# A change to a kernel

A Trainium2 kernel in Tile for eight cores. Each change is traced through the code before it is run; then its result is given, and at the end why.

## The inputs

From the reference program:

~~~python
kernel_name = 'mk_macaron_d2_jaxref_r8_62f761'
~~~

The reference program's inputs, by name, type and shape, before any split over the cores:

~~~text
L0_attn_x: bfloat16 [4, 512, 128]
L0_attn_qkv_w: bfloat16 [3072, 128]
L0_attn_out_w: bfloat16 [128, 1024]
L0_attn_bias_p: bfloat16 [16, 1, 1]
L0_attn_bias_a: bfloat16 [16, 1, 1]
L0_attn_rope_freqs: bfloat16 [32]
L0_ffn_gate_w: bfloat16 [32, 128]
L0_ffn_gate_b: bfloat16 [32]
L0_ffn_w1: bfloat16 [32, 129, 512]
L0_ffn_w2: bfloat16 [32, 513, 128]
L1_attn_Wq: bfloat16 [128, 128]
L1_attn_Wk: bfloat16 [128, 128]
L1_attn_Wv: bfloat16 [128, 128]
L1_attn_Wo: bfloat16 [128, 128]
L1_ffn_w_gate: bfloat16 [352, 128]
L1_ffn_w_up: bfloat16 [352, 128]
L1_ffn_w_down: bfloat16 [128, 352]
~~~

## The kernel

This version passes the check below. Parts that the changes do not touch are left out, as marked.

~~~python
import numpy as np
import concourse.bass as bass
from concourse.replica_groups import get_hbm_peer
from concourse import mybir
BF = mybir.dt.bfloat16
F32 = mybir.dt.float32
FR = mybir.dt.float32r
F16 = mybir.dt.float16
I32 = mybir.dt.int32
A = mybir.AluOpType
AF = mybir.ActivationFunctionType
AX = mybir.AxisListType
G = [list(range(8))]
EPS = 1e-5
MAGIC = 1.5 * 2.0**22
RTIE = 1.0 + 2.0**-21
def input_shard_spec():
    e8 = ("core_a", "core_b", "hbm")
    return {
        "L0_attn_x": (("core_a", "core_b"), None, None),
        "L0_attn_out_w": (None, "hbm"),
        "L0_attn_bias_p": ("hbm", None, None),
# ... lines 23 to 63 left out
def kernel(tc, ins, outs):
    nc = tc.nc
    out = outs[0]
    V, S, T, P = nc.vector, nc.scalar, nc.tensor, nc.gpsimd
# ... lines 68 to 75 left out
    with contextlib.ExitStack() as es:
# ... lines 77 to 81 left out
        def ct(shape, dt, name):
            return cp.tile(shape, dt, name=name)
        mmc = [0]
        def mm_tile(name="mm", dt=F32, slot=None):
            if slot is None:
                slot = mmc[0] % 2
                mmc[0] += 1
            return ps_mm.tile([128, 512 if dt == F32 else 1024], dt, name=name, tag="mm%d" % slot)
        def acc_pair(name):
            return [ps_acc.tile([128, 512], F32, name=name + str(i), tag="acc%d" % i) for i in range(2)]
        def act_tables(set_id, ap):
            S.add_instruction(
                mybir.InstLoadActFuncSet(
                    act_func_set_id=set_id, name=nc.get_next_instruction_name(),
                    ins=[S.lower_ap(ap)], outs=[S.lower_ap(ap)],
                )
            )
        ET = mybir.EngineType
        es.enter_context(tc.manual_schedule(engines={ET.PE, ET.Activation, ET.DVE, ET.Pool}))
        fillers = []
        def F(n=1):
            for _ in range(n):
                if fillers:
                    fillers.pop(0)()
        pos = ct([128, 512], F32, "pos")
        P.iota(pos[:], [[1, 512]], base=0, channel_multiplier=0, allow_small_or_imprecise_dtypes=True)
        dist = wp.tile([128, 896], F32, name="dist", tag="ee", bufs=3)
        P.iota(dist[:], [[1, 896]], base=-384, channel_multiplier=-1, allow_small_or_imprecise_dtypes=True)
        xb = ct([128, 4, 128], BF, "xb")
        nc.sync.dma_start(out=xb[:], in_=ins["L0_attn_x"][0].rearrange("(t p) d -> p t d", p=128))
        cst = ct([128, 516], F32, "cst")
        S.dma_start(out=cst[:], in_=cst_d.ap())
        ident = cst[:, 0:128]
        gwb = ct([32, 128], BF, "gwb")
        nc.sync.dma_start(out=gwb[:], in_=ins["L0_ffn_gate_w"][:, :])
        pa = ct([128, 2, 8], BF, "pa")
        for j, nm_ in enumerate(("L0_attn_bias_p", "L0_attn_bias_a")):
            src = ins[nm_][:, 0, 0]
            nc.sync.dma_start(out=pa[:, j, :], in_=bass.AP(tensor=src.tensor, offset=src.offset, ap=[[0, 128], [1, 8]]))
        frb = ct([128, 1], BF, "frb")
        for i in range(4):
            nc.sync.dma_start(out=frb[32 * i : 32 * i + 32, :], in_=ins["L0_attn_rope_freqs"][:].unsqueeze(1))
        w1 = ins["L0_ffn_w1"]
        w2 = ins["L0_ffn_w2"]
        w1sb = ct([128, 4, 512], BF, "w1sb")
        nc.sync.dma_start(out=w1sb[:], in_=w1[:, 0:128, :].rearrange("e d j -> d e j"))
        b1sb = ct([1, 4, 512], BF, "b1sb")
        nc.sync.dma_start(out=b1sb[:], in_=w1[:, 128:129, :].rearrange("e o j -> o e j"))
        w2sb = ct([128, 4, 4, 128], BF, "w2sb")
        for e in range(4):
            nc.sync.dma_start(out=w2sb[:, e], in_=w2[e, 0:512, :].rearrange("(c j) o -> j c o", j=128))
        b2sb = ct([1, 4, 128], BF, "b2sb")
        nc.sync.dma_start(out=b2sb[:], in_=w2[:, 512:513, :].rearrange("e o j -> o e j"))
        wqkv = ct([128, 3, 4, 128], BF, "wqkv")
        for j in range(3):
            P.dma_start(
                out=wqkv[:, j],
                in_=ins["L0_attn_qkv_w"][bass.ds(half * 512 + j * 1024, 512), :].rearrange("(t p) d -> p t d", p=128),
            )
        owb = ct([128, 4, 128], BF, "owb")
        nc.sync.dma_start(out=owb[:], in_=ins["L0_attn_out_w"][:, :].rearrange("d (t f) -> d t f", f=128))
        augw = ct([2, 2, 2, 128], F16, "augw")
        P.dma_start(
            out=augw[:].rearrange("p j g c -> p (j g c)"), in_=aug_d.ap()[bass.ds(half, 1)].rearrange("a p c -> (a p) c")
        )
        augp = ct([2, 512], F16, "augp")
        nc.sync.dma_start(out=augp[:], in_=augp_d.ap())
        wq1 = ct([128, 2, 64], BF, "wq1")
        nc.sync.dma_start(out=wq1[:, 0, :], in_=ins["L1_attn_Wq"][:, :])
        nc.sync.dma_start(out=wq1[:, 1, :], in_=ins["L1_attn_Wk"][:, :])
        wv1 = ct([128, 64], BF, "wv1")
        nc.sync.dma_start(out=wv1[:], in_=ins["L1_attn_Wv"][:, :])
        wo1b = ct([128, 2, 128], BF, "wo1b")
        P.memset(wo1b[:], 0.0)
        wos = ins["L1_attn_Wo"][:, :]
        for i in range(4):
            for l in range(2):
                nc.sync.dma_start(
                    out=wo1b[16 * i + 8 * l : 16 * i + 8 * l + 8, :, :],
                    in_=wos.rearrange("(g i r) d -> i r g d", i=4, r=8)[i],
                )
        wfb = ct([96, 256], BF, "wfb")
        V.memset(wfb[:], 0.0)
        nc.sync.dma_start(out=wfb[0:44, 0:128], in_=ins["L1_ffn_w_gate"][:, :])
        nc.sync.dma_start(out=wfb[0:44, 128:256], in_=ins["L1_ffn_w_up"][:, :])
        nc.sync.dma_start(out=wfb[64:96, 0:176], in_=ins["L1_ffn_w_down"][:, :].rearrange("o (h j) -> (o h) j", h=2))
        identb = ct([128, 128], BF, "identb")
        P.tensor_copy(identb[:], ident)
        epsc = ct([128, 1], F32, "epsc")
        V.memset(epsc[:], EPS)
        onesz = ct([1, 16], BF, "onesz")
        P.memset(onesz[:], 0.0)
        P.memset(onesz[:, 0:8], 1.0)
        ones8 = ct([1, 8], BF, "ones8")
        P.memset(ones8[:], 1.0)
        hg6 = ct([1, 1], F32, "hg6")
        V.memset(hg6[:], 0.0)
        act_tables(6, hg6[:])
        S.activation(dist[:], dist[:], AF.Abs)
        onesf = ct([128, 128], F32, "onesf")
        V.memset(onesf[:], 1.0)
        pac = ct([128, 3, 8], F32, "pac")
        frq = ct([128, 1], F32, "frq")
        cosT = ct([128, 512], F32, "cosT")
        sinT = ct([128, 512], F32, "sinT")
        Lt = wp.tile([128, 8, 896], F32, name="Lt", tag="lt")
        Et = wp.tile([128, 8, 512], F32, name="Et", tag="every")
        VH = ct([128, 4, 8, 128], FR, "VH")
        wT = ct([128, 3, 512], BF, "wT")
        wR = ct([128, 2, 512], BF, "wR")
        owT = ct([128, 4, 128], F32, "owT")
        ang = wp.tile([128, 512], F32, name="ang", tag="ta", bufs=2)
        nn = wp.tile([128, 512], F32, name="nn", tag="tb", bufs=2)
        RB = 1.5 * 2.0**23
        C1 = 6.28125
        C2 = float(2 * np.pi - C1)
        PI = 3.1415925
        ropes = [
            lambda: V.tensor_copy(frq[:], frb[:]),
            lambda: V.tensor_scalar(ang[:], pos[:], frq[:, 0:1], None, A.mult),
            lambda: V.tensor_scalar(nn[:], ang[:], float(1 / (2 * np.pi)), RB, A.mult, A.add),
            lambda: V.tensor_scalar(nn[:], nn[:], RB, None, A.subtract),
            lambda: V.scalar_tensor_tensor(ang[:], nn[:], -C1, ang[:], A.mult, A.add),
            lambda: V.scalar_tensor_tensor(ang[:], nn[:], -C2, ang[:], A.mult, A.add),
            lambda: V.tensor_scalar(nn[:], ang[:], float(np.pi / 2), float(-2 * np.pi), A.is_gt, A.mult),
            lambda: V.scalar_tensor_tensor(nn[:], ang[:], float(np.pi / 2), nn[:], A.add, A.add),
            lambda: V.tensor_scalar(ang[:], ang[:], PI, -PI, A.min, A.max),
            lambda: V.tensor_scalar(nn[:], nn[:], PI, -PI, A.min, A.max),
        ]
        def R(n):
            for _ in range(n):
                if ropes:
                    ropes.pop(0)()
        def sines():
            act_tables(9, hg6[:])
            S.activation(cosT[:], nn[:], AF.Sin)
            S.activation(sinT[:], ang[:], AF.Sin)
            P.tensor_scalar(sinT[:], sinT[:], cst[:, 256:257], None, A.mult)
        def bias_tables(h0, h1):
            for h in range(h0, h1):
                S.activation(Lt[:, h, :], dist[:], AF.Ln, scale=pac[:, 1, h : h + 1], bias=1.0)
        def bias_factors(h0, h1):
            for h in range(h0, h1):
                S.activation(Et[:, h, :], Lt[:, h, 256:768], AF.Exp, scale=pac[:, 2, h : h + 1])
        def w_transposes(j):
            ps = ps_sc.tile([128, 2048], BF, name="wtp", tag="sc")
            for t in range(4):
                T.transpose(ps[:, t * 128 : t * 128 + 128], wqkv[:, j, t, :] if j < 3 else owb[:, t, :], identb[:])
            if j == 3:
                V.tensor_copy(owT[:].rearrange("p t d -> p (t d)"), ps[:, 0:512])
                return
            V.tensor_copy(wT[:, j, :], ps[:, 0:512])
            if j < 2:
                src = wT[:, j, :].rearrange("p (h two f) -> p h two f", two=2, f=32)
                dst = wR[:, j, :].rearrange("p (h two f) -> p h two f", two=2, f=32)
                P.tensor_copy(dst[:, :, 0, :], src[:, :, 1, :])
                P.tensor_copy(dst[:, :, 1, :], src[:, :, 0, :])
        gs = ct([128, 2], F32, "gs")
        g2 = ct([128, 2], F32, "g2")
        uns = ct([128, 1], F32, "uns")
        unsi = ct([128, 1], I32, "unsi")
        safe8 = ct([128, 1], F32, "safe8")
        def gram(j):
            gp = ps_sc.tile([128, 2, 512], F32, name="gram", tag="sc")[:, 0, :]
            for t in range(4):
                w_ = wT[:, j, t * 128 : t * 128 + 128]
                T.matmul(gp[:, t * 128 : t * 128 + 128], w_, w_, start=True, stop=True)
            gj = wp.tile([128, 512], F32, name="gj", tag="pt", bufs=4)
            S.activation(gj[:], gp, AF.Square, accum_out=gs[:, j : j + 1])
        def gram_flag():
            gp = ps_sc.tile([128, 2, 512], F32, name="gram", tag="sc")[:, 0, :]
            T.matmul(gp[:, 0:2], onesf[:], gs[:], start=True, stop=True)
            V.tensor_copy(g2[:], gp[:, 0:2])
            V.tensor_scalar(uns[:], g2[:, 0:1], g2[:, 1:2], float(30.0**4 / 2.0**16), A.mult, A.is_ge)
            V.tensor_copy(unsi[:], uns[:])
            V.tensor_scalar(safe8[:], uns[:], -0.125, 0.125, A.mult, A.add)
        def bias_params():
            V.tensor_scalar(pac[:, 0:2, :], pa[:], 0.01, None, A.max)
            V.tensor_scalar(pac[:, 2, :], pac[:, 0, :], -1.0, None, A.mult)
            V.tensor_scalar(pac[:, 0, :], pac[:, 0, :], -8.0, None, A.mult)
        x32 = ct([128, 4, 128], F32, "x32")
        V.tensor_copy(x32[:], xb[:])
        def layernorm(x, nt, xn, during=None):
            st = wp.tile([128, nt, 6], F32, name="lnst", tag="lnst")
            mv = wp.tile([128, nt, 2], F32, name="lnmv", tag="lnmv")
            for t in range(nt):
                V.bn_stats(st[:, t, :], x[:, t, :])
            for t in range(nt):
                V.bn_aggr(mv[:, t, :], st[:, t, :])
            rs = wp.tile([128, nt], F32, name="lnrs", tag="lnrs")
            S.activation(rs[:], mv[:, :, 1], AF.Ln, bias=epsc[:, 0:1])
            S.activation(rs[:], rs[:], AF.Exp, scale=-0.5)
            if during:
                during()
            for t in range(nt):
                V.tensor_scalar(xn[:, t, :], x[:, t, :], mv[:, t, 0:1], rs[:, t : t + 1], A.subtract, A.mult)
        def transpose_split(xn, nt, xh, xl):
            ps = mm_tile("xT")
            for t in range(nt):
                T.transpose(ps[:, t * 128 : t * 128 + 128], xn[:, t, :], ident)
            S.copy(xh, ps[:, 0 : nt * 128])
            V.tensor_tensor(xl, ps[:, 0 : nt * 128], xh, A.subtract)
        def transpose_hi(xn, nt, xh):
            ps = mm_tile("xT", slot=1)
            for t in range(nt):
                T.transpose(ps[:, t * 128 : t * 128 + 128], xn[:, t, :], ident)
            S.copy(xh, ps[:, 0 : nt * 128])
            return ps
        def warm_up(n, wu=None):
            if wu is None:
                wu = acc_pair("warm")[0][:]
            for i in range(n):
                T.matmul(wu, wT[:, 0, 0:128], wT[:, i % 3, :], start=True, stop=True)
        def quant(x, nb, np_, dst, floor, tag, xn=None, c=None, gate=None):
            am = wp.tile([np_, nb], F32, name="qam", tag=tag + "am")
            V.tensor_reduce(am[:], x, AX.X, A.max, apply_absolute_value=True)
            yield
            sc = wp.tile([np_, nb], F32, name="qsc", tag=tag + "sc")
            V.tensor_scalar(sc[:], am[:], 1.0 / 6.0, floor, A.mult, A.max)
            yield
            rs = wp.tile([np_, nb], F32, name="qrs", tag=tag + "rs")
            V.tensor_scalar(rs[:], sc[:], RTIE, None, A.mult)
            yield
            V.reciprocal(rs[:], rs[:])
            if gate:
                gate(rs)
            yield
            V.tensor_tensor(xn, x, rs[:].unsqueeze(2).to_broadcast([np_, nb, 16]), A.mult)
            yield
            V.tensor_scalar(c.bitcast(I32), xn.bitcast(I32), 0x7F800000, None, A.bitwise_and)
            yield
            V.tensor_scalar(c, c, 1.0, MAGIC, A.max, A.mult)
            yield
            V.tensor_tensor(xn, xn, c, A.add)
            yield
            V.tensor_tensor(xn, xn, c, A.subtract)
            yield
            V.tensor_tensor(dst, xn, sc[:].unsqueeze(2).to_broadcast([np_, nb, 16]), A.mult)
            yield
        bg = [iter(())]
        def B(n):
            for _ in range(n):
                next(bg[0], None)
        gwT = ct([128, 64], BF, "gwT")
        def prep_gate():
            ps = mm_tile("gwps", BF)
            T.transpose(ps[:, 0:32], gwb[:], identb[0:32, 0:32])
            V.tensor_copy(gwT[:].rearrange("p (l e) -> p l e", l=2), ps[:, 0:32].unsqueeze(1).to_broadcast([128, 2, 32]))
        def moe(xn, xh, xl, idx):
            lg = mm_tile("lg")
            T.matmul(lg[0:64, :], gwT[:], xh, start=True, stop=False)
            T.matmul(lg[0:64, :], gwT[:], xl, start=False, stop=True)
            F()
            v8 = wp.tile([64, 8], F32, name="v8", tag="v8")
            V.max(v8[:], lg[0:64, :])
            nm = wp.tile([64, 1], F32, name="nm", tag="nm")
            V.tensor_scalar(nm[:], v8[:, 0:1], -1.0, None, A.mult)
            ex = wp.tile([64, 512], F32, name="ex", tag="av0", bufs=2)[:]
            sm = wp.tile([64, 1], F32, name="sm", tag="sm")
            S.activation(ex, lg[0:64, :], AF.Exp, bias=nm[:, 0:1], accum_out=sm[:])
            mk = wp.tile([64, 512], F32, name="mk", tag="mk")
            V.tensor_scalar(mk[:], lg[0:64, :], v8[:, 7:8], None, A.is_ge)
            F()
            rs = wp.tile([64, 1], F32, name="mrs", tag="mrs")
            V.reciprocal(rs[:], sm[:])
            M = wp.tile([64, 512], F32, name="M", tag="M")
            V.scalar_tensor_tensor(M[:], ex, rs[:, 0:1], mk[:], A.mult, A.mult)
            R(1)
            mt = mm_tile("mt")
            for t in range(4):
                T.transpose(mt[:, t * 32 : t * 32 + 32], M[0:32, t * 128 : t * 128 + 128], ident[0:32, 0:32])
            MT = wp.tile([128, 4, 32], F32, name="MT", tag="MT")
            V.tensor_copy(MT[:].rearrange("p t e -> p (t e)"), mt[:, 0:128])
            F()
            mg = mm_tile("mg")
            for t in range(4):
                T.matmul(mg[:, 0:32], xn[:, t, :], MT[:, t, :], start=(t == 0), stop=(t == 3))
            ms = wp.tile([128, 8, 4], F32, name="ms", tag="ms")
            V.tensor_copy(ms[:].rearrange("p a b -> p (a b)"), mg[:, 0:32])
            mr = wp.tile([128, 8, 4], F32, name="mr", tag="mr")
            with tc.collective(replica_groups=G, shared_outs=[mr[:]], sems=1, alternate_barrier_sems=True) as cc:
                inc = cc.remote_dma_broadcast_einops(mr[:], ms[:], remote_sem=cc.sems[0], rearrange="R P S F -> S P R F")
                F(2)
                hp = mm_tile("hp")
                for ec in range(16):
                    T.matmul(
                        hp[:, ec * 16 : ec * 16 + 16], b1sb[:, ec // 4, (ec % 4) * 128 : (ec % 4) * 128 + 128], onesz[:],
                        start=(ec == 0), stop=False, skip_group_check=True,
                    )
                cc.wait_inc(cc.sems[0], inc, acquire=[mr[:]])
            mhl = wp.tile([128, 4, 2, 8], F16, name="mhl", tag="mhl")
            mre = mr[:].rearrange("p r e -> p e r")
            V.tensor_copy(mhl[:, :, 0, :], mre)
            V.tensor_tensor(mhl[:, :, 1, :], mre, mhl[:, :, 0, :], A.subtract)
            for ec in range(16):
                e, c = ec // 4, ec % 4
                T.matmul(
                    hp[:, ec * 16 : ec * 16 + 16], w1sb[:, e, c * 128 : c * 128 + 128],
                    mhl[:, e].rearrange("p a b -> p (a b)"), start=False, stop=(ec == 15), skip_group_check=True,
                )
            B(4)
            hs = wp.tile([128, 16, 8], F32, name="hs", tag="hs")
            V.tensor_reduce(hs[:], hp[:, 0:256].rearrange("p (a l r) -> p a r l", l=2, r=8), AX.X, A.add)
            hg = wp.tile([128, 16, 8], F32, name="hg", tag="hg")
            S.activation(hg[:], hs[:], AF.Gelu)
            F()
            act_tables(6, hg6[0:1, 0:1])
            B(2)
            hh = wp.tile([128, 16, 2, 8], F16, name="hh", tag="hh")
            V.tensor_copy(hh[:, :, 0, :], hg[:])
            V.tensor_tensor(hh[:, :, 1, :], hg[:], hh[:, :, 0, :], A.subtract)
            F()
            op = mm_tile("op")
            T.matmul(op[0:16, :], onesz[:], b2sb[:].rearrange("o e d -> o (e d)"), start=True, stop=False, skip_group_check=True)
            for e in range(4):
                for c in range(4):
                    T.matmul(
                        op[0:16, e * 128 : e * 128 + 128], hh[:, e * 4 + c].rearrange("p l r -> p (l r)"), w2sb[:, e, c, :],
                        start=False, stop=(e == 3 and c == 3), skip_group_check=True,
                    )
            osb = wp.tile([16, 512], F32, name="osb", tag="mk")
            V.tensor_copy(osb[:], op[0:16, :])
            oall = wp.tile([64, 128], F32, name="oall", tag="oall")
            with tc.collective(replica_groups=G, shared_outs=[oall[:]], sems=1, alternate_barrier_sems=True) as cc:
                inc = 0
                for l in range(2):
                    inc += cc.remote_dma_broadcast_einops(
                        oall[32 * l : 32 * l + 32, :], osb[8 * l : 8 * l + 8, :], remote_sem=cc.sems[0],
                        rearrange="R S (e d) -> S (R e) d", sizes={"e": 4},
                    )
                B(3)
                F(2)
                cc.wait_inc(cc.sems[0], inc, acquire=[oall[:]])
            return M, oall
        wall = ct([128, 8, 152], F32, "wall")
        wsrc = ct([128, 152], F32, "wsrc")
        def blocks(ap):
            return ap.rearrange("p (b s) -> p b s", s=16)
        def prep_weights():
            wa = wp.tile([128, 2, 512], F32, name="wa", tag="pt", bufs=4)
            wf, wz, wc = wa[0:96, 0, 0:256], wa[0:96, 0, 256:512], wa[0:96, 1, 0:256]
            wn = wa[0:96, 1, 256:512]
            V.tensor_copy(wf, wfb[:])
            V.memset(wsrc[:], 0.0)
            yield
            yield from quant(blocks(wf), 16, 96, blocks(wz), 1e-12, "w", blocks(wn), blocks(wc))
            ps = ps_sc.tile([128, 2, 512], F32, name="wgp", tag="sc")[:, 0, :]
            T.transpose(ps[:, 0:44], wz[0:44, 0:128], ident[0:44, 0:44])
            T.transpose(ps[:, 44:88], wz[0:44, 128:256], ident[0:44, 0:44])
            T.transpose(ps[0:88, 88:120], wz[64:96, 0:88], ident[64:96, 64:96])
            T.transpose(ps[0:88, 120:152], wz[64:96, 88:176], ident[64:96, 64:96])
            yield
            S.copy(wsrc[:, 0:88], ps[:, 0:88])
            S.copy(
                wsrc[0:88, 88:152].rearrange("p (s h o) -> p s h o", s=2, h=2),
                ps[0:88, 88:152].rearrange("p (s o h) -> p s h o", s=2, h=2),
            )
            yield
        bg[0] = prep_weights()
        xn = ct([128, 4, 128], F32, "xn")
        xh = ct([128, 512], F16, "xh")
        xl = ct([128, 512], F16, "xl")
        layernorm(x32, 4, xn)
        bias_params()
        R(1)
        prep_gate()
        transpose_split(xn, 4, xh[:], xl[:])
        bias_tables(0, 2)
        wqp = ct([128, 2, 2, 128], BF, "wqp")
        wo1 = ct([128, 2, 128], F32, "wo1")
        maskb = ct([128, 128], BF, "maskb")
        grp8 = ct([128, 128], FR, "grp8")
        negid = ct([128, 128], FR, "negid")
        def attn1_weights():
            P.tensor_copy(maskb[:], cst[:, 128:256])
            P.tensor_scalar(negid[:], ident, -1.0, None, A.mult)
            P.tensor_copy(grp8[:], cst[:, 260:388])
            P.memset(wqp[:], 0.0)
            for j in range(2):
                for g in range(2):
                    for l in range(3):
                        P.tensor_copy(
                            wqp[:, j, g, :].rearrange("p (i f) -> p i f", f=32)[:, :, 8 * l : 8 * l + 8],
                            wq1[:, j, g * 32 : g * 32 + 32].rearrange("p (i f) -> p i f", f=8),
                        )
            P.tensor_copy(wo1[:], wo1b[:])
        def value_ones():
            for t in range(4):
                P.tensor_copy(VH[:, t, :, 64:128], onesf[:, 0:64].unsqueeze(1).to_broadcast([128, 8, 64]))
        fillers += [
            lambda: (R(1)),
            lambda: (bias_tables(2, 4)),
            lambda: (bias_tables(4, 6), R(3)),
            lambda: (bias_tables(6, 8), act_tables(10, hg6[:]), R(5)),
            lambda: (value_ones()),
            lambda: (sines()),
            lambda: (w_transposes(0), w_transposes(1)),
            lambda: (gram(0), gram(1), w_transposes(2)),
            lambda: (bias_factors(0, 2), gram_flag(), w_transposes(3)),
        ]
        M, oall = moe(xn, xh[:], xl[:], 0)
        attn1_weights()
        yp = mm_tile("yp")
        for t in range(4):
            T.matmul(yp[:, t * 128 : t * 128 + 128], M[:, t * 128 : t * 128 + 128], oall[:], start=True, stop=True)
        xf = x32[:].rearrange("p t d -> p (t d)")
        V.scalar_tensor_tensor(xf, yp[:], 0.5, xf, A.mult, A.add)
        layernorm(x32, 4, xn, lambda: B(2))
        warm_up(10)
        xps = transpose_hi(xn, 4, xh[:])
        bias_factors(2, 4)
        VL = wp.tile([128, 4, 8, 64], FR, name="VL", tag="vl8")
        def project_v(t, vp):
            T.matmul(vp, xh[:, t * 128 : t * 128 + 128], wT[:, 2, :], start=True, stop=False)
            T.matmul(vp, xl[:, t * 128 : t * 128 + 128], wT[:, 2, :], start=False, stop=True)
        def values_high(t, vp):
            S.copy(VH[:, t, :, 0:64], vp.rearrange("p (h f) -> p h f", f=64))
        def values_rest(t, vp):
            T.matmul(vp, negid[:], VH[:, t, :, 0:64], start=False, stop=True, skip_group_check=True)
        def values_low(t, vp):
            S.copy(VL[:, t], vp.rearrange("p (h f) -> p h f", f=64))
        oT = wp.tile([128, 4, 512], F32, name="oT", tag="big8")
        halves = {}
        def project_mm(pr, j, a, slot=0):
            p_ = mm_tile("qa", slot=slot)
            T.matmul(p_[:], (wT, wR)[a][:, j, pr * 128 : pr * 128 + 128], xh[:], start=True, stop=True)
            return p_
        def project_rot(p_, j, a):
            t_ = wp.tile([128, 512], F32, name="ta", tag=("ta", "tb")[a], bufs=2)
            V.tensor_tensor(t_[:], p_[:], (cosT, sinT)[a][:], A.mult)
            if a == 0:
                halves[0] = t_
                return None
            qr = wp.tile([128, 512], FR, name="qr%d" % j, tag="qr%d" % j, bufs=2)
            P.tensor_tensor(qr[:], halves[0][:], t_[:], A.add)
            return qr
        def project(pr, j):
            project_rot(project_mm(pr, j, 0), j, 0)
            return project_rot(project_mm(pr, j, 1), j, 1)
        def attn0(true_max):
            yps = []
            rots = {}
            mrows = {}
            scs = {}
            def row_max(pr):
                q_, k_ = rots[pr]
                if True:
                    mrow = wp.tile([1, 2, 512], F32, name="mrow", tag="rc")
                    mcol = wp.tile([128, 2, 4], F32, name="mcol", tag="mcol")
                    for i in range(2):
                        for t in range(4):
                            sc = ps_sc.tile([128, 2, 512], F32, name="scm", tag="sc")
                            T.matmul(
                                sc[:, 0, :], q_[64 * i : 64 * i + 64, t * 128 : t * 128 + 128], k_[64 * i : 64 * i + 64, :],
                                start=True, stop=True, tile_position=(64 * i, 0),
                            )
                            zz = wp.tile([128, 2, 512], F32, name="zm", tag="ee", bufs=3)
                            V.scalar_tensor_tensor(
                                zz[:, 0, :], Lt[:, 2 * pr + i, 384 - 128 * t : 896 - 128 * t], pac[:, 0, 2 * pr + i : 2 * pr + i + 1],
                                sc[:, 0, :], A.mult, A.add,
                            )
                            V.tensor_reduce(mcol[:, i, t : t + 1], zz[:, 0, :], AX.X, A.max, negate=True)
                            mp = mm_tile("mp", slot=0)
                            T.transpose(mp[0:1, 0:128], mcol[:, i, t : t + 1], ident)
                            V.tensor_copy(mrow[:, i, t * 128 : t * 128 + 128], mp[0:1, 0:128])
                mrows[pr] = mrow
            def scores(pr, kt):
                if kt == 0 and true_max:
                    row_max(pr)
                q_, k_ = rots[pr]
                sc = ps_sc.tile([128, 2, 512], F32, name="sc", tag="sc")
                for i in range(2):
                    T.matmul(
                        sc[:, i, :], k_[64 * i : 64 * i + 64, kt * 128 : kt * 128 + 128], q_[64 * i : 64 * i + 64, :],
                        start=True, stop=not true_max, tile_position=(64 * i, 0), skip_group_check=true_max,
                    )
                    if true_max:
                        T.matmul(sc[:, i, :], onesf[0:1, :], mrows[pr][:, i, :], start=False, stop=True, skip_group_check=True)
                scs[pr, kt] = sc
            def probs(pr, kt, between=None):
                sc = scs[pr, kt]
                zz = wp.tile([128, 2, 512], F32, name="zz", tag="ee", bufs=3)
                pt = wp.tile([128, 2, 512], FR, name="pt", tag="pt", bufs=4)
                if kt == 1 and not true_max:
                    S.activation(zz[:], sc[:], AF.Exp, scale=safe8[:, 0:1])
                    P.tensor_tensor(pt[:], zz[:], Et[:, 2 * pr : 2 * pr + 2, :], A.mult)
                else:
                    for i in range(2):
                        h = 2 * pr + i
                        V.scalar_tensor_tensor(
                            zz[:, i, :], Lt[:, h, 384 - 128 * kt : 896 - 128 * kt], pac[:, 0, h : h + 1], sc[:, i, :], A.mult, A.add
                        )
                    if between:
                        between()
                    S.activation(pt[:], zz[:], AF.Exp, scale=0.125 if true_max else safe8[:, 0:1])
                return pt
            def values(pr, kt, pt, acc, first, last):
                for i in range(2):
                    h = 2 * pr + i
                    T.matmul(acc[i][:], VH[:, kt, h, :], pt[:, i, :], start=first, stop=False, skip_group_check=True)
                    T.matmul(acc[i][0:64, :], VL[:, kt, h, :], pt[:, i, :], start=False, stop=last, skip_group_check=True)
            rcs = {}
            def normalize(pr, acc):
                rc = [wp.tile([64, 2, 256], F32, name="rc", tag=("ta", "tb")[c], bufs=2) for c in range(2)]
                for c in range(2):
                    for i in range(2):
                        S.activation(rc[c][:, i, :], acc[i][64:128, 256 * c : 256 * c + 256], AF.Ln)
                    S.activation(rc[c][:], rc[c][:], AF.Exp, scale=-1.0)
                    for i in range(2):
                        V.tensor_tensor(
                            oT[64 * i : 64 * i + 64, pr, 256 * c : 256 * c + 256],
                            acc[i][0:64, 256 * c : 256 * c + 256], rc[c][:, i, :], A.mult,
                        )
            def evacuate(pr, acc):
                av = [wp.tile([128, 512], F32, name="av", tag="av%d" % i, bufs=2) for i in range(2)]
                S.copy(av[0][:], acc[0][:])
                V.tensor_copy(av[1][:], acc[1][:])
                rcs[pr] = av
            def normalize_ln(pr):
                rc = wp.tile([64, 2, 512], F32, name="rc", tag="rc")
                for i in range(2):
                    S.activation(rc[:, i, :], rcs[pr][i][64:128], AF.Ln)
                rcs[pr] = (rcs[pr], rc)
            def normalize_sb(pr):
                av, rc = rcs[pr]
                S.activation(rc[:], rc[:], AF.Exp, scale=-1.0)
            def normalize_mul(pr):
                av, rc = rcs[pr]
                for i in range(2):
                    (V if i < pr else P).tensor_tensor(
                        oT[64 * i : 64 * i + 64, pr, :], av[i][0:64, :], rc[:, i, :], A.mult
                    )
            def out_proj(pr):
                if not yps:
                    yps.append(mm_tile("yo", slot=1))
                yp = yps[0]
                for t in range(4):
                    T.matmul(
                        yp[:, t * 128 : t * 128 + 128], oT[:, pr, t * 128 : t * 128 + 128], owT[:, pr, :],
                        start=(pr == 0 and t == 0), stop=(pr == 3), skip_group_check=True,
                    )
            if true_max:
                rots[0] = [project(0, j) for j in range(2)]
            else:
                V.tensor_tensor(xl[:], xps[:, 0:512], xh[:], A.subtract)
                rots[0] = []
                first = []
                for j in range(2):
                    p_ = ps_sc.tile([128, 2, 512], F32, name="qa0", tag="sc")
                    for a in range(2):
                        T.matmul(p_[:, a, :], (wT, wR)[a][:, j, 0:128], xh[:], start=True, stop=True)
                    first.append(p_)
                vps = [mm_tile("vp", slot=i)[:] for i in range(2)]
                for f_ in (project_v, values_high, values_rest, values_low):
                    for i, t in enumerate((0, 2)):
                        f_(t, vps[i])
                for j in range(2):
                    t_ = [wp.tile([128, 512], F32, name="ta", tag=("ta", "tb")[a], bufs=2) for a in range(2)]
                    for a in range(2):
                        V.tensor_tensor(t_[a][:], first[j][:, a, :], (cosT, sinT)[a][:], A.mult)
                    qr = wp.tile([128, 512], FR, name="qr%d" % j, tag="qr%d" % j, bufs=2)
                    (P if j == 0 else V).tensor_tensor(qr[:], t_[0][:], t_[1][:], A.add)
                    rots[0].append(qr)
                B(99)
                with tc.collective(
                    replica_groups=G, shared_outs=[wall[:]], sems=1, alternate_barrier_sems=True
                ) as cc:
                    inc = cc.remote_dma_broadcast_einops(wall[:], wsrc[:], remote_sem=cc.sems[0], repeat="R p f -> S p R f")
                    cc.wait_inc(cc.sems[0], inc, acquire=[wall[:]])
            if true_max:
                units = [(pr, kt) for pr in range(4) for kt in range(4)]
                for pr in range(4):
                    acc = acc_pair("acc")
                    for kt in range(4):
                        scores(pr, kt)
                        values(pr, kt, probs(pr, kt), acc, kt == 0, kt == 3)
                    normalize(pr, acc)
                    out_proj(pr)
                    if pr < 3:
                        rots[pr + 1] = [project(pr + 1, j) for j in range(2)]
            else:
                units = [(pr, kt) for pr in range(4) for kt in (1, 0, 2, 3)]
                parts = [(pr, j, a) for pr in range(1, 4) for j in range(2) for a in range(2)]
                pmm = {}
                def part_mm(k):
                    if k < 12:
                        pmm[k] = project_mm(*parts[k], slot=k % 2 if k < 7 else 0)
                def part_rot(k):
                    if k < 12:
                        pr_, j_, a_ = parts[k]
                        q_ = project_rot(pmm[k], j_, a_)
                        if a_ == 1:
                            rots.setdefault(pr_, []).append(q_)
                part_mm(0)
                part_mm(1)
                scores(*units[0])
                scores(*units[1])
                vps = [t_[:] for t_ in acc_pair("vps")]
                pts = {}
                accs = {}
                def do_values(w):
                    pw = w // 4
                    if w % 4 == 0:
                        return
                    if w % 4 == 1:
                        accs[pw] = acc_pair("acc")
                    values(pw, units[w][1], pts[w], accs[pw], w % 4 == 1, w % 4 == 3)
                def first_values(pw):
                    values(pw, 1, pts[4 * pw], accs[pw], False, False)
                early = {0: (0, 1), 1: (2, 3), 2: (4, 5), 3: (6,)}
                for u in range(16):
                    m, pw = u % 4, u // 4
                    def next_first():
                        if u < 15:
                            pts[u + 1] = probs(*units[u + 1])
# ... lines 697 to 740 left out
                    elif u == 1:
                        warm_up(6)
                do_values(15)
                normalize_mul(2)
# ... lines 745 to 748 left out
        ysb = wp.tile([128, 512], F32, name="ysb", tag="ysb")
# ... lines 750 to 753 left out
        def pair_exchange(dst, src, during=None):
            with tc.collective(replica_groups=G, shared_outs=[dst], sems=1, alternate_barrier_sems=True) as cc:
                for arm in tc.SwitchCoreId([ET.Pool], n=128):
                    peer = get_hbm_peer(arm.pa)
                    cc.remote_dma(
                        dst, src, remote_sem=cc.sems[0], pid=peer.peer_pid, routing_id=peer.peer_routing_id,
                        dma_engine_mask=peer.peer_dma_mask,
                    )
                if during:
                    during()
                cc.wait_inc(cc.sems[0], 16, acquire=[dst])
        ypart = wp.tile([128, 512], F32, name="ypart", tag="every")
        pair_exchange(ypart[:], ysb[:], lambda: V.tensor_tensor(xf, xf, ysb[:], A.add))
        V.tensor_tensor(xf, xf, ypart[:], A.add)
        l1b = wp.tile([128, 7168], FR, name="l1b", tag="lt")
        V1 = l1b[:, 0:4096].rearrange("p (t h f) -> p t h f", t=4, f=128)
        grp = l1b[:, 4096:4608].rearrange("p (i f) -> p i f", f=128)
        def attn1_pads():
            zr = wp.tile([128, 512], F32, name="zr", tag="ee", bufs=3)
            P.memset(zr[:], 0.0)
            for i in range(8):
                P.tensor_copy(l1b[:, 512 * i : 512 * i + 512], zr[:])
            b_ = V1[:, 0, 0, 64:80]
            for t in range(4):
                d_ = bass.AP(
                    tensor=b_.tensor, offset=b_.offset + 1024 * t, ap=[list(b_.ap[0]), [512, 2], [144, 4], [1, 16]]
                )
                P.tensor_copy(d_, onesf[:].rearrange("p (g i f) -> p g i f", g=2, f=16))
# ... lines 782 to 795 left out
        def together(gens, lead=0):
            for _ in range(lead):
                next(gens[0], None)
            live = list(gens)
            while live:
                for g_ in list(live):
                    if next(g_, 0) is not None:
                        live.remove(g_)
        def ffn(dst, nw):
            mv, rs, gus, ths = [], [], [None] * 2, [None] * 2
            for t in range(2):
                st = wp.tile([128, 6], F32, name="lnst", tag="lnst%d" % t)
                mv.append(wp.tile([128, 2], F32, name="lnmv", tag="lnmv%d" % t))
                rs.append(wp.tile([128, 1], F32, name="lnrs", tag="lnrs%d" % t))
# ... lines 810 to 813 left out
            act_tables(10, hg6[:])
            warm_up(nw)
            def gate_up(t):
                V.tensor_scalar(xno[:, t, :], xo[:, t, :], mv[t][:, 0:1], rs[t][:], A.subtract, A.mult)
                yield
                xw = wp.tile([128, 3, 128], F32, name="xw", tag="xw%d" % t)
# ... lines 820 to 824 left out
                xqT = wp.tile([128, 128], F32, name="xqTs", tag="xqTs%d" % t)
# ... lines 826 to 829 left out
                gu = ps_sc.tile([128, 2, 512], F32, name="gu", tag="sc")
# ... lines 831 to 833 left out
                th = wp.tile([128, 512], F32, name="th", tag="ta", bufs=2)
# ... lines 835 to 840 left out
            def add(t):
                V.scalar_tensor_tensor(dst[:, t, :], yps[t][:, 0:128], 0.25, xo[:, t, :], A.mult, A.add)
            def gate(t, n):
                def busy(scale):
                    wu = ps_sc.tile([128, 2, 512], F32, name="warm", tag="sc")
                    T.matmul(wu[0:22, 0, 0:128], scale[:], onesf[:], start=True, stop=True)
                    warm_up(n, wu[:, 0, :])
                return busy
            def hidden(t, n):
                gu = gus[t]
                a_ = wp.tile([128, 2, 512], F32, name="ffa", tag="pt", bufs=4)
                b_ = wp.tile([128, 2, 512], F32, name="ffb", tag="pt", bufs=4)
# ... lines 853 to 861 left out
                hqT = wp.tile([128, 512], F32, name="hqTs", tag="tb", bufs=2)
# ... lines 863 to 875 left out
        def warm_scores(n):
            warm_up(n, ps_sc.tile([128, 2, 512], F32, name="warm", tag="sc")[:, 0, :])
# ... lines 878 to 882 left out
        xpart = wp.tile([128, 2, 256], F16, name="xpart", tag="every")
        def own_tokens():
            V.tensor_copy(xh[:, bass.ds(half * 256, 256)], xhl[:, 0, :])
            P.tensor_copy(xl[:, bass.ds(half * 256, 256)], xhl[:, 1, :])
# ... lines 887 to 889 left out
        yT = wp.tile([128, 2, 512], F32, name="yT", tag="vl8")
        qk1 = wp.tile([128, 2, 2, 512], FR, name="qk1", tag="big8")
# ... lines 892 to 898 left out
        for g in range(2):
            pq = ps_sc.tile([128, 2, 512], F32, name="pq", tag="sc")
# ... lines 901 to 905 left out
        def v1_slots(g, l):
            b_ = V1[:, 0, 4 * g, 8 * l : 8 * l + 8]
            return bass.AP(tensor=b_.tensor, offset=b_.offset, ap=[list(b_.ap[0]), [1024, 4], [144, 4], [1, 8]])
        def split(g):
            hq_ = wp.tile([128, 2, 512], FR, name="hq_", tag="pt", bufs=4)
            S.copy(hq_[:], pqs[g][:])
            sq = wp.tile([128, 2, 512], FR, name="sq", tag="pt", bufs=4)
            S.activation(sq[:], hq_[:].bitcast(F32), AF.Square)
            for j in range(2):
                V.scalar_tensor_tensor(
                    qk1[:, g, j, :], hq_[:, j, :].bitcast(F32), cst[:, 257 + j : 258 + j], pqs[g][:, j, :], A.mult, A.add
                )
            return sq
        def norm_max(g, sq, nr, j0, j1):
            for j in range(j0, j1):
                T.matmul(nr[j - j0][:], grp8[:], sq[:, j, :], start=True, stop=True)
            for j in range(j0, j1):
                V.tensor_reduce(nmx[:, g, j : j + 1], nr[j - j0][:], AX.X, A.max)
        def unsafe_a(g):
            V.tensor_tensor(un1[:, g : g + 1], nmx[:, g, 0:1], nmx[:, g, 1:2], A.mult)
            V.tensor_scalar(un1[:, g : g + 1], un1[:, g : g + 1], 8.0 * 60.0**2, None, A.is_ge)
        def unsafe_b(g):
            fp_ = mm_tile("fp", slot=0)
            T.matmul(fp_[:, 0:1], onesf[:], un1[:, g : g + 1], start=True, stop=True)
            V.tensor_scalar(safe1[:, g : g + 1], fp_[:, 0:1], 0.5, IR8, A.is_lt, A.mult)
            V.tensor_copy(un2[:, g : g + 1], fp_[:, 0:1])
# ... lines 932 to 936 left out
        def scores1(g, kt, hs):
            q0 = kt * 128
            n = 512 - q0
            sc = ps_sc.tile([128, 2, 512], F32, name="sc1", tag="sc")
# ... lines 941 to 956 left out
        def values_in(l):
            for g in range(2):
                if l == 0:
                    S.copy(v1_slots(g, 0), vsrc[g])
                else:
                    V.tensor_tensor(v1_slots(g, 1), vsrc[g], v1_slots(g, 0).bitcast(F32), A.subtract)
        warm_up(3, mm_tile("warm", slot=0))
        unsafe_b(0)
        sq1 = split(1)
        values_in(0)
        values_in(1)
        def attn1(fast):
            zp = []
            def values(aa, g, kt, hs, p1):
                q0 = kt * 128
                for a, i in enumerate(hs):
                    T.matmul(
                        aa[g][:, q0:512], V1[:, kt, g * 4 + i, :], p1[:, a, :],
                        start=(kt == 0 and i == 0), stop=(kt == 3 and i == 3), skip_group_check=True,
                    )
            def normalize(g, aa, c0, c1):
                rc = wp.tile([64, 512], F32, name="rc1", tag=("ta", "tb")[c0 // 256], bufs=2)[:, c0:c1]
                S.activation(rc, aa[g][64:128, c0:c1], AF.Ln)
                S.activation(rc, rc, AF.Exp, scale=-1.0)
                V.tensor_tensor(yT[0:64, g, c0:c1], aa[g][0:64, c0:c1], rc, A.mult)
            def out_proj(g, t0, t1):
                if not zp:
                    zp.append(mm_tile("z1", slot=1))
                for t in range(t0, t1):
                    T.matmul(
                        zp[0][:, t * 128 : t * 128 + 128], yT[0:64, g, t * 128 : t * 128 + 128], wo1[0:64, g, :],
                        start=(g == 0 and t == 0), stop=(g == 1), skip_group_check=True,
                    )
            sq_ = [first1 if fast else scores1(*units1[0])]
            if fast:
                warm_up(5)
            sq_.append(scores1(*units1[1]))
            aa = acc_pair("aa")
            prev = None
            for u, (g, kt, hs) in enumerate(units1):
                n = 512 - kt * 128
                pl = sq_.pop(0)
                pt = wp.tile([128, 2, 512], FR, name="p1", tag="ee", bufs=3)
# ... lines 1000 to 1007 left out
                if fast and u in (1, 2, 3, 4, 6, 7, 8, 9, 10, 11, 12, 13):
                    warm_up(2 if u in (1, 2, 8, 9) else 1, spare)
                if fast and u in (1, 2):
                    norm_max(1, sq1, [mm_tile("nr1", slot=0)], u - 1, u)
# ... lines 1012 to 1031 left out
        def subtract_max():
            mpad = wp.tile([128, 4, 128], F32, name="mpad", tag="ta", bufs=2)
            for g in range(2):
                V.memset(mpad[:], 0.0)
                for i in range(4):
                    for t in range(4):
                        n = t * 128 + 128
                        sc = ps_sc.tile([128, 2, 512], F32, name="scm", tag="sc")
# ... lines 1040 to 1049 left out
                mh = wp.tile([128, 512], FR, name="mh", tag="tb", bufs=2)
                S.copy(mh[:], mp[:])
                ml = wp.tile([128, 512], FR, name="ml", tag="tb", bufs=2)
                V.scalar_tensor_tensor(ml[:], mh[:].bitcast(F32), cst[:, 259:260], mp[:], A.mult, A.add)
                V.tensor_tensor(qk1[:, g, 0, :], qk1[:, g, 0, :].bitcast(F32), ml[:].bitcast(F32), A.add)
        zo = wp.tile([128, 2, 128], F32, name="zo", tag="ex")
        zw = wp.tile([128, 2, 128], F32, name="zw", tag="mk")
# ... lines 1057 to 1061 left out
        zpart = wp.tile([128, 256], F32, name="zpart", tag="every")
# ... lines 1063 to 1068 left out
        oall_ = wp.tile([128, 8, 256], BF, name="oall_", tag="every")
# ... lines 1070 to 1079 left out
~~~

## The check

Each version is built for the chip and then run in the instruction-level simulator with its race detector on. The run must end, and the outputs must be finite and agree with the reference within bounds. A version can fail by a data race, a semaphore race, a deadlock, NaN or inf, wrong values, a read of memory that it has not written, or a refusal by the build. The simulator fills memory that was never written with NaN and refuses most reads of bytes that still belong to an earlier tile. Tile gives a tile its slot at its first write; tiles of one tag take their slots in the order in which the code first writes them, while other ready work may be reordered; a deadlock over slots is found when the kernel is built.

## Change 1, to the kernel above

~~~diff
--- before.py
+++ after.py
@@ -291,7 +291,7 @@
             if wu is None:
                 wu = acc_pair("warm")[0][:]
             for i in range(n):
-                T.matmul(wu, wT[:, 0, 0:128], wT[:, i % 3, :], start=True, stop=True)
+                T.matmul(wu, wT[:, 0, 0:128], wT[:, i % 2, :], start=True, stop=True)
         def quant(x, nb, np_, dst, floor, tag, xn=None, c=None, gate=None):
             am = wp.tile([np_, nb], F32, name="qam", tag=tag + "am")
             V.tensor_reduce(am[:], x, AX.X, A.max, apply_absolute_value=True)
@@ -362,6 +362,8 @@
             with tc.collective(replica_groups=G, shared_outs=[mr[:]], sems=1, alternate_barrier_sems=True) as cc:
                 inc = cc.remote_dma_broadcast_einops(mr[:], ms[:], remote_sem=cc.sems[0], rearrange="R P S F -> S P R F")
                 F(2)
+                if idx:
+                    warm_up(3)
                 hp = mm_tile("hp")
                 for ec in range(16):
                     T.matmul(
@@ -379,6 +381,8 @@
                     hp[:, ec * 16 : ec * 16 + 16], w1sb[:, e, c * 128 : c * 128 + 128],
                     mhl[:, e].rearrange("p a b -> p (a b)"), start=False, stop=(ec == 15), skip_group_check=True,
                 )
+            if idx:
+                warm_up(2)
             B(4)
             hs = wp.tile([128, 16, 8], F32, name="hs", tag="hs")
             V.tensor_reduce(hs[:], hp[:, 0:256].rearrange("p (a l r) -> p a r l", l=2, r=8), AX.X, A.add)
@@ -410,6 +414,7 @@
                         rearrange="R S (e d) -> S (R e) d", sizes={"e": 4},
                     )
                 B(3)
+                warm_up(5)
                 F(2)
                 cc.wait_inc(cc.sems[0], inc, acquire=[oall[:]])
             return M, oall
@@ -487,7 +492,7 @@
         xf = x32[:].rearrange("p t d -> p (t d)")
         V.scalar_tensor_tensor(xf, yp[:], 0.5, xf, A.mult, A.add)
         layernorm(x32, 4, xn, lambda: B(2))
-        warm_up(10)
+        warm_up(8)
         xps = transpose_hi(xn, 4, xh[:])
         bias_factors(2, 4)
         VL = wp.tile([128, 4, 8, 64], FR, name="VL", tag="vl8")
~~~

### Trace

1. The hunks, in order.
 - `warm_up`: the moving operand goes from `wT[:, i % 3, :]` to `wT[:, i % 2, :]`, so planes 0 and 1 of `wT` are read and plane 2 is not.
 - In `moe`, first collective: `if idx: warm_up(3)`, using tag acc0 in PSUM and planes 0 and 1.
 - In `moe`, after the w1 matmuls: `if idx: warm_up(2)`, same buffers.
 - In `moe`, second collective: `warm_up(5)` without a condition, between `B(3)` and `F(2)`.
 - After the second `layernorm`: `warm_up(10)` becomes `warm_up(8)`.

2. Are the two conditional calls built? The printed call is `moe(xn, xh[:], xl[:], 0)`, so `idx` is 0 and both branches are skipped when the code is traced. This matters, because at those places no filler has written `wT` yet. A call with a nonzero `idx` is not printed. One made after the first would find `wT` complete.

3. Has `wT` been written when `warm_up(5)` is traced? The fillers have nine entries, and `F` pops from the front:
 - after `lg`: entry 0;
 - after `mk`: entry 1;
 - after `MT`: entry 2;
 - `F(2)` in the first collective: entries 3 and 4 (`value_ones`);
 - after the Gelu: entry 5 (`sines`);
 - after `hh`: entry 6, `(w_transposes(0), w_transposes(1))`;
 - then `warm_up(5)`;
 - then `F(2)`: entries 7 and 8. Entry 7 holds `w_transposes(2)`.
 So at the new call planes 0 and 1 have writers, through `V.tensor_copy(wT[:, j, :], ps[:, 0:512])`, and plane 2 has none.

4. Which planes does the new call touch? The stationary operand is `wT[:, 0, 0:128]` every time. The moving planes for i = 0, 1, 2, 3, 4 are 0, 1, 0, 1, 0. With the old `i % 3`, trip i = 2 would have read plane 2 before its copy, which is NaN in the simulator. The first hunk removes exactly that read. Each copy writes all 512 columns of its plane on 128 partitions, so the operands are fully covered.

5. Is the read ordered behind the copy? Both copies precede the matmuls in the trace, and Tile records the read-after-write from VectorE to TensorE and emits the wait. The later write of plane 2 covers other bytes. If the tracker lumped the planes together, VectorE would only wait for five matmuls that depend on nothing later.

6. Can that wait close a cycle under `manual_schedule`, where the listed engines keep the written order? TensorE has: transposes of entry 6, the `op` matmuls, any transposes from `B(3)`, the five warm matmuls, then the grams. VectorE has: the `wT` copies of entry 6, the `osb` copy, its `B(3)` work, then the copy of plane 2. The copies need the transposes, which need `wqkv` and `identb`, both issued far earlier. No warm matmul needs the second collective's `wait_inc`, and that wait needs no warm result. Nothing points backwards.

7. What of the PSUM slot? `acc_pair("warm")[0]` is a [128, 512] F32 tile of tag acc0, 2 KiB per partition, one bank. No earlier acc tile is written in the printed code. Its only accessors are the five matmuls, so its release depends on them alone. `warm_up(8)` then writes a second acc0 tile after them on the same TensorE queue. The sibling acc1 tile is never written, so it takes no slot. The pool's `bufs` line is left out, but even a single slot is freed by instructions already ahead.

8. Could the warm matmuls disturb `op`, `hp` or another accumulation group? They use `start=True`, which the Trainium skill's PSUM page says clears the has_written bits of the whole bank across the written quadrants. That bank belongs to the live acc0 tile alone; `op` and `hp` have the mm tags, and grams and transposes have tag sc. No group is open in acc0, and no engine reads the bank there, so neither a clear nor a bank collision reaches other data.

9. Are the operands legal? BF16 stationary of 128 columns, BF16 moving of 512, F32 output of 512 columns in one bank, as the skill's limit on moving columns allows.

10. Does `warm_up(8)` change anything consumed? Its result is never read; `transpose_hi` fixes `slot=1`, and `mmc` is not advanced by `warm_up`. Calls passing `wu`, such as `busy` and `warm_scores`, come after all three planes exist; their values change, but in the printed lines these outputs are only heating. The consumer of `spare` is partly left out.

11. Forecast: the riskiest new access is the read of `wT` in `warm_up(5)`, one filler before plane 2 exists; it is closed by `wT[:, i % 2, :]` together with entry 6 having been popped. No fault is found, so a pass is expected, with a small remainder for left-out lines.

Verdict before the run: it passes the check (chance of passing: 93 in 100).

### Result

The version passed the check.

## Why change 1 passed

A near version read memory that it had not written, or went out of bounds:

~~~text
concourse.bass_interp.WorkerFailure: Worker process crashed during simulation: 1 (exit code 1), 2 (exit code 1), 3 (exit code 1), 5 (exit code 1), 6 (exit code 1), 7 (exit code 1), 8 (exit code 1)
Worker 1 raised RuntimeError: Attempt to read data for sbuf tensor wT_199 (id: 38) accessed memory that's uninitialized
(The other workers' errors are in this exception's `raised`, and on stderr.)
~~~

From that version to this one:

~~~diff
--- before.py
+++ after.py
@@ -292,5 +292,5 @@
                 wu = acc_pair("warm")[0][:]
             for i in range(n):
-                T.matmul(wu, wT[:, 0, 0:128], wT[:, i % 3, :], start=True, stop=True)
+                T.matmul(wu, wT[:, 0, 0:128], wT[:, i % 2, :], start=True, stop=True)
         def quant(x, nb, np_, dst, floor, tag, xn=None, c=None, gate=None):
             am = wp.tile([np_, nb], F32, name="qam", tag=tag + "am")
~~~

The tightest place is `warm_up(5)` inside the second collective of `moe`. It stands after the filler that holds `w_transposes(0), w_transposes(1)` and before `F(2)`, whose first entry holds `w_transposes(2)`. So when it is issued, planes 0 and 1 of `wT` have writers (`V.tensor_copy(wT[:, j, :], ps[:, 0:512])`) and plane 2 has none.

With `wT[:, i % 2, :]` the five trips read planes 0, 1, 0, 1, 0, and the stationary operand is always plane 0. Every byte read is written earlier, and Tile orders the matmul behind the copy.

The near version differs only in `i % 3`: trips 0, 1, 2, 3, 4 read planes 0, 1, 2, 0, 1, so trip 2 reads plane 2 before its copy. Its message says that a read of `wT_199` met uninitialized memory. It names the tensor and not the instruction; trip 2 of that call is the reader that the code leaves, since the versions differ in nothing else and every other `warm_up` that is built in the printed code comes after the copy of plane 2. The deciding rule, that bytes must be written before they are read, comes from the check and the message; the plane order comes from the code.

On a chip the near version would multiply leftover SBUF bytes into a warm tile whose result the call never uses (not run).

The trace in hindsight. The right cause was reached in steps 3 and 4: filler 6 popped, filler 7 pending, and trip 2 as the one bad read. The nine fillers and the pops recount correctly. Step 4's "which is NaN in the simulator" misses the form: the near version's run stopped on an uninitialized read of `wT_199`. Step 8's "grams and transposes have tag sc" is too wide: the transposes into `mt`, `xT` and `gwps` go to `mm_tile`; none uses an acc tag, so its conclusion stands. Step 7 noted that `bufs` is left out but holds even for a single slot; step 10 rested on the partly left-out use of `spare`, a doubt that the pass settles for the simulator only.

To carry over. When a call of a helper that reads planes of a tile is moved earlier among queued fillers, list which planes have been written at that point and run the helper's index for every trip.
